# First feed-forward product as three float32r products with the second layernorm's gain and shift folded into the weights and bias, and the edges' centred ReLU moved from VectorE to ScalarE

A Trainium2 kernel in raw Bass, reviewed for correctness before it was run.

## The reference

~~~python
import numpy as np
import jax
import jax.numpy as jnp
def _softmax(x, axis=-1):
    return jax.nn.softmax(x, axis=axis)
def _gelu(x):
    return jax.nn.gelu(x, approximate=True)
def _silu(x):
    return jax.nn.silu(x)
def _sigmoid(x):
    return jax.nn.sigmoid(x)
def _layernorm(x, axis=-1, eps=1e-05):
    m = jnp.mean(x, axis=axis, keepdims=True)
    v = jnp.var(x, axis=axis, keepdims=True)
    return (x - m) / jnp.sqrt(v + eps)
def _scatter_add(tgt, idx, src, axis=0):
    return tgt.at[idx].add(src)
def _segment_sum(src, seg, n):
    return jax.ops.segment_sum(src, seg, n)
kernel_name = 'mk_gnn_preln_d1_gnn_r32_be3610'
def setup_inputs(seed: int=0):
    np.random.seed(seed)
    _w = jnp.asarray
    def _rec_inputs():
        import jax
        import jax.numpy as jnp
        _gk = jax.random.key(seed)
        x = -0.000202 + 1 * jax.random.normal(jax.random.fold_in(_gk, 1), (50000, 128), jnp.float32)
        src = jax.random.randint(jax.random.fold_in(_gk, 2), (25000,), 0, 50000, jnp.int32)
        dst = jnp.minimum((50000 * jax.random.uniform(jax.random.fold_in(_gk, 3), (25000,)) ** 2.0).astype(jnp.int32), 49999)
        _o = jnp.argsort(dst, stable=True)
        src = src[_o]
        dst = dst[_o]
        edge_attr_128 = 4.59472e-05 + 1.00006 * jax.random.normal(jax.random.fold_in(_gk, 11), (25000, 128), jnp.float32)
        return (x, src, dst, edge_attr_128)
    x, src, dst, edge_attr_128 = _rec_inputs()
    def _L0_gnn_setup():
        import jax, jax.numpy as jnp
        import numpy as np
        N = 50000
        E = 625000
        D = 128
        DF = 4 * D
        def layernorm(x, gamma, beta, eps=1e-05):
            mu = jnp.mean(x, axis=-1, keepdims=True)
            var = jnp.var(x, axis=-1, keepdims=True)
            return (x - mu) * jax.lax.rsqrt(var + eps) * gamma + beta
        key = jax.random.key(seed)
        ks = jax.random.split(key, 12)
        s = 1.0 / np.sqrt(D)
        sf = 1.0 / np.sqrt(DF)
        return {'x': jax.random.normal(ks[0], (N, D), jnp.float32), 'edge_index': jax.random.randint(ks[1], (2, E), 0, N, jnp.int32), 'edge_attr': jax.random.normal(ks[2], (E, D), jnp.float32), 'g1': jnp.ones((D,), jnp.float32), 'b1': jnp.zeros((D,), jnp.float32), 'g2': jnp.ones((D,), jnp.float32), 'b2': jnp.zeros((D,), jnp.float32), 'eps_gin': jnp.zeros((), jnp.float32), 'Wg1': jax.random.uniform(ks[3], (D, D), jnp.float32, -s, s), 'bg1': jnp.zeros((D,), jnp.float32), 'Wg2': jax.random.uniform(ks[4], (D, D), jnp.float32, -s, s), 'bg2': jnp.zeros((D,), jnp.float32), 'Wf1': jax.random.uniform(ks[5], (D, DF), jnp.float32, -s, s), 'bf1': jnp.zeros((DF,), jnp.float32), 'Wf2': jax.random.uniform(ks[6], (DF, D), jnp.float32, -sf, sf), 'bf2': jnp.zeros((D,), jnp.float32)}
    _L0_gnn_all = _L0_gnn_setup()
    _L0_gnn_in = {k: v for k, v in _L0_gnn_all.items() if k in ('g1', 'b1', 'g2', 'b2', 'eps_gin', 'Wg1', 'bg1', 'Wg2', 'bg2', 'Wf1', 'bf1', 'Wf2', 'bf2')}
    del _L0_gnn_all
    return {'x': x, 'src': src, 'dst': dst, 'edge_attr_128': edge_attr_128, 'L0_gnn_g1': _L0_gnn_in['g1'], 'L0_gnn_b1': _L0_gnn_in['b1'], 'L0_gnn_g2': _L0_gnn_in['g2'], 'L0_gnn_b2': _L0_gnn_in['b2'], 'L0_gnn_eps_gin': _L0_gnn_in['eps_gin'], 'L0_gnn_Wg1': _L0_gnn_in['Wg1'], 'L0_gnn_bg1': _L0_gnn_in['bg1'], 'L0_gnn_Wg2': _L0_gnn_in['Wg2'], 'L0_gnn_bg2': _L0_gnn_in['bg2'], 'L0_gnn_Wf1': _L0_gnn_in['Wf1'], 'L0_gnn_bf1': _L0_gnn_in['bf1'], 'L0_gnn_Wf2': _L0_gnn_in['Wf2'], 'L0_gnn_bf2': _L0_gnn_in['bf2']}
def reference(x, src, dst, edge_attr_128, L0_gnn_g1, L0_gnn_b1, L0_gnn_g2, L0_gnn_b2, L0_gnn_eps_gin, L0_gnn_Wg1, L0_gnn_bg1, L0_gnn_Wg2, L0_gnn_bg2, L0_gnn_Wf1, L0_gnn_bf1, L0_gnn_Wf2, L0_gnn_bf2):
    import jax
    import jax.numpy as jnp
    def _L0_gnn_ref(x, edge_index, edge_attr, g1, b1, g2, b2, eps_gin, Wg1, bg1, Wg2, bg2, Wf1, bf1, Wf2, bf2):
        import jax, jax.numpy as jnp
        import numpy as np
        N = 50000
        E = 625000
        D = 128
        DF = 4 * D
        def layernorm(x, gamma, beta, eps=1e-05):
            mu = jnp.mean(x, axis=-1, keepdims=True)
            var = jnp.var(x, axis=-1, keepdims=True)
            return (x - mu) * jax.lax.rsqrt(var + eps) * gamma + beta
        src = edge_index[0]
        dst = edge_index[1]
        xn = layernorm(x, g1, b1)
        msg = jax.nn.relu(xn[src] + edge_attr)
        aggr = jax.ops.segment_sum(msg, dst, num_segments=N)
        h = (1.0 + eps_gin) * xn + aggr
        h = jax.nn.relu(h @ Wg1 + bg1) @ Wg2 + bg2
        x = x + h
        xn2 = layernorm(x, g2, b2)
        f = jax.nn.gelu(xn2 @ Wf1 + bf1, approximate=False) @ Wf2 + bf2
        return x + f
    edge_index = jnp.stack([src, dst])
    h = jnp.maximum(_layernorm(x, axis=-1), 0.0)
    x = x + _L0_gnn_ref(h, edge_index, edge_attr_128, L0_gnn_g1, L0_gnn_b1, L0_gnn_g2, L0_gnn_b2, L0_gnn_eps_gin, L0_gnn_Wg1, L0_gnn_bg1, L0_gnn_Wg2, L0_gnn_bg2, L0_gnn_Wf1, L0_gnn_bf1, L0_gnn_Wf2, L0_gnn_bf2)
    return x
_drawn_inputs = setup_inputs
def setup_inputs(seed=0):
    import zlib
    import numpy as np
    out = dict(_drawn_inputs(seed))
    spreads = {'L0_gnn_g1': (1.0, 0.2),
     'L0_gnn_b1': (0.0, 0.418),
     'L0_gnn_g2': (1.0, 0.6),
     'L0_gnn_b2': (0.0, 0.687),
     'L0_gnn_bg1': (0.0, 0.331),
     'L0_gnn_bg2': (0.0, 0.1),
     'L0_gnn_bf1': (0.0, 0.375),
     'L0_gnn_bf2': (0.0, 0.1)}
    factors = {}
    for name, (base, spread) in spreads.items():
        noise = np.random.default_rng([zlib.crc32(name.encode()), seed]).standard_normal(out[name].shape)
        drawn = base * np.exp(spread * noise) if base else spread * noise
        out[name] = jnp.asarray(drawn.astype(out[name].dtype))
    for name, factor in factors.items():
        out[name] = (out[name] * factor).astype(out[name].dtype)
    return out
~~~

## The kernel before

This version passed the check below.

Parts that the change does not touch are left out, as marked.

~~~python
from contextlib import ExitStack
import concourse.bass as bass
from concourse import mybir
ALU = mybir.AluOpType
ACT = mybir.ActivationFunctionType
F32 = mybir.dt.float32
I32 = mybir.dt.int32
BF16 = mybir.dt.bfloat16
P = 128
J = 4
BLOCK = P * J
NODE_TURN = 6
EDGE_TURN = 3
EPS = 1e-5
EDGE_LAG = 3
NODE_LAG = 7
SP_LAG = 9
SUMS_AT = 2
LEAD = 3
class Item:
    def __init__(self, value, unroll, k, rows):
        self.value, self.unroll, self.k, self.rows = value, unroll, k, rows
# ... lines 23 to 60 left out
def edges_beside_nodes(eng, edges, nodes, edge_lag, node_lag, step):
# ... lines 62 to 70 left out
    for t in range(last * NODE_TURN, nodes.count + node_lag):
        peeled(t)
def reached(eng, sem, value):
    if isinstance(value, int) and value <= 0:
        return
    eng.wait_ge(sem, value)
def gnn_kernel(nc, x, edge_attr, edge_cols, dst_rows, g1, b1, g2, b2, eps_gin,
               Wg1, bg1, Wg2, bg2, Wf1, bf1, Wf2, bf2, out):
    N, D = x.shape
    E = edge_attr.shape[0]
    DF = Wf1.shape[1]
    KF = DF // P
    NB, NC = -(-N // BLOCK), -(-E // BLOCK)
    NB_TAIL, NC_TAIL = (N - (NB - 1) * BLOCK) // J, (E - (NC - 1) * BLOCK) // J
    assert LEAD <= EDGE_LAG
    assert D == P and NB_TAIL * J + (NB - 1) * BLOCK == N and NC_TAIL * J + (NC - 1) * BLOCK == E
    NODES, EDGES = Work(NB, NB_TAIL, NODE_TURN), Work(NC, NC_TAIL, EDGE_TURN)
    ZERO_W = 1024
    ZERO_ROWS = 4096
    AGGR_ROWS = -(-(N + BLOCK) // ZERO_W) * ZERO_W
    aggr = nc.dram_tensor("aggr_sums", (AGGR_ROWS, D), F32, kind="Internal").ap()
    FINE_ROWS = 6 * ZERO_ROWS
    ZERO_PARTS = ([(hi - ZERO_ROWS // 2, hi) for hi in range(AGGR_ROWS, AGGR_ROWS - FINE_ROWS, -ZERO_ROWS // 2)]
# ... lines 94 to 96 left out
    with ExitStack() as ctx:
        def sb(name, shape, dt=F32):
            return ctx.enter_context(nc.sbuf_tensor(name, shape, dt))
        def pb(name):
            return ctx.enter_context(nc.psum_tensor(name, [P, J, P], F32))
        def sem(name):
            return ctx.enter_context(nc.semaphore(name))
# ... lines 104 to 121 left out
        b1e_col = sb("b1e_col", [P, 1])
        bg1_col = sb("bg1_col", [P, 1])
        bg1e_col = sb("bg1e_col", [P, 1])
        g2_col = sb("g2_col", [P, 1])
        b2_col = sb("b2_col", [P, 1])
        bf1_col = sb("bf1_col", [P, KF])
        wg1 = sb("wg1", [P, D])
        wg2 = sb("wg2", [P, D])
        wf1 = sb("wf1", [P, DF])
        wf2 = sb("wf2", [P, KF, D])
        o_dst = sb("o_dst", [NC, BLOCK], I32)
        o_high, o_low, o_high_limit, o_low_limit, o_above, o_below, o_bad = (
            sb(f"o_{n}", [NC, 1]) for n in ("high", "low", "high_limit", "low_limit", "above", "below", "bad"))
        o_flag = sb("o_flag", [1, 1], I32)
        e_x, e_attr, e_relu, e_scaled, e_attrb, e_sum, e_msg, e_merged = (
            sb(f"e_{n}", [P, 3, J, D]) for n in ("x", "attr", "relu", "scaled", "attrb", "sum", "msg", "merged"))
        e_cols = sb("e_cols", [P, 3, 2, J], I32)
        e_dst = sb("e_dst", [P, 3, BLOCK], I32)
        e_dstf, e_toward, e_count, e_extra = (
            sb(f"e_{n}", [P, 3, J]) for n in ("dstf", "toward", "count", "extra"))
        e_match = sb("e_match", [P, 3, J * (J + 1) // 2 * P])
        e_index = sb("e_index", [P, 3, J], I32)
        e_stat = sb("e_stat", [P, 3, 2, J, 6])
        e_mom = sb("e_mom", [P, 3, 2, J, 2])
        e_var = sb("e_var", [P, 3, 2, J])
        e_rstd = sb("e_rstd", [P, 3, J])
        n_x, n_h, n_x2b = (sb(f"n_{n}", [P, 6, J, D]) for n in ("x", "h", "x2b"))
        n_aggr, n_relu, n_x2 = (sb(f"n_{n}", [P, 3, J, D]) for n in ("aggr", "relu", "x2"))
        n_z, n_zg, n_in, n_z2, n_out = (sb(f"n_{n}", [P, 2, J, D]) for n in ("z", "zg", "in", "z2", "out"))
        n_inT, n_gT, n_z2T = (sb(f"n_{n}", [P, 2, J, P]) for n in ("inT", "gT", "z2T"))
        n_act = sb("n_act", [P, KF, J, P])
        n_stat = sb("n_stat", [P, 6, 2, J, 6])
        n_mom = sb("n_mom", [P, 6, 2, J, 2])
        n_var, n_rstd = (sb(f"n_{n}", [P, 6, 2, J]) for n in ("var", "rstd"))
        n_stat2 = sb("n_stat2", [P, 6, J, 6])
        n_mom2 = sb("n_mom2", [P, 6, J, 2])
        n_shift, n_var2, n_rstd2, n_shift2 = (
            sb(f"n_{n}", [P, 6, J]) for n in ("shift", "var2", "rstd2", "shift2"))
        p_in, p_g, p_gout, p_z2, p_out, p_merged = (
            pb(f"p_{n}") for n in ("in", "g", "gout", "z2", "out", "merged"))
        p_f = [pb(f"p_f{i}") for i in range(2)]
        (s_edge_param, s_node_param, s_const, s_ones, s_eps, s_scaled_params, s_b1g, s_bias, s_zeros, s_part, s_rows,
         s_order_in, s_bounds, s_order, s_bad, s_flag) = (sem(f"s_{n}") for n in (
             "edge_param", "node_param", "const", "ones", "eps", "scaled_params", "b1g", "bias", "zeros", "part", "rows",
             "order_in", "bounds", "order", "bad", "flag"))
        s_zeroed = [sem(f"s_zeroed{i}") for i in range(len(ZERO_PARTS))]
        q_attr, q_cols, q_dst, q_gather, q_scatter = (
            ring_sems(f"q_{n}", 3) for n in ("attr", "cols", "dst", "gather", "scatter"))
        (s_ecopy, s_etoward, s_estat, s_emom, s_erelu, s_estatu, s_emomu, s_evar0, s_evar, s_erstd,
         s_escaled, s_eattrb, s_esum, s_emsg, s_ematch, s_eextra, s_eindex, s_emm, s_emerged) = (
            sem(f"s_e{n}") for n in (
                "copy", "toward", "stat", "mom", "relu", "statu", "momu", "var0", "var", "rstd",
                "scaled", "attrb", "sum", "msg", "match", "extra", "index", "mm", "merged"))
        q_x, q_aggr, q_out = ring_sems("q_x", 6), ring_sems("q_aggr", 3), ring_sems("q_out", 2)
        (s_nstat, s_nmom, s_nrelu, s_nstatu, s_nmomu, s_nvar0, s_nvar, s_nrstd, s_nshift, s_nz, s_nh,
         s_nzg, s_nin, s_tin, s_inT, s_g, s_gT, s_gout, s_x2, s_stat2, s_mom2, s_var2, s_rstd2,
         s_shift2, s_x2b, s_z2, s_tz2, s_z2T, s_f, s_act, s_fout, s_nout) = (
            sem(f"s_n{n}") for n in (
                "stat", "mom", "relu", "statu", "momu", "var0", "var", "rstd", "shift", "z", "h",
                "zg", "in", "tin", "inT", "g", "gT", "gout", "x2", "stat2", "mom2", "var2", "rstd2",
                "shift2", "x2b", "z2", "tz2", "z2T", "f", "act", "fout", "out"))
        def rows_of(dram, item, work):
            if item.is_number(work.count - 1):
                start = 0
            else:
                start = item.value * (-item.unroll * BLOCK * D) + (dram.shape[0] - BLOCK * (item.k + 1)) * D
            return dram.rearrange("n d -> (n d)")[bass.ds(start, item.rows * J * D)].rearrange(
                "(p j d) -> p j d", j=J, d=D)
        def row(vector, times=None):
            if times is None:
                return vector.unsqueeze(0).to_broadcast([P, D])
            return vector.unsqueeze(0).unsqueeze(0).to_broadcast([P, times, D])
        EDGE_PARAMS = [(g1_row[:], row(g1, J)), (b1_row[:], row(b1, J))]
        NODE_PARAMS = [
# ... lines 196 to 203 left out
        SCATTERED = 16 * J
        MATCH_AT = [sum(J - i for i in range(a)) * P for a in range(J)]
# ... lines 206 to 218 left out
        def _(sp):
# ... lines 220 to 229 left out
            def set_to_zero(parts):
                for part in parts:
                    lo, hi = ZERO_PARTS[part]
                    a = (hi - lo) * D // P // ZERO_W
                    sp.dma_start(aggr[lo:hi, :].rearrange("(p a r) d -> p a (r d)", p=P, a=a),
                                 zeros[:].unsqueeze(1).to_broadcast([P, a, ZERO_W])).then_inc(s_zeroed[part], 16)
            def load_ends(c):
                s = c.slot(3)
# ... lines 238 to 250 left out
            def load_x(b):
# ... lines 252 to 254 left out
                sp.dma_start(n_x[0:b.rows, b.slot(6)], rows).then_inc(q_x[b.slot(6)], 16)
            def step(node, edge, halves, apart):
                if (c := edge(0)) is not None and apart and c.is_number(LEAD):
                    set_to_zero(range(zero_parts_begun(0), len(ZERO_PARTS)))
# ... lines 259 to 266 left out
                if (b := node(SP_LAG)) is not None:
                    rows = rows_of(out, b, NODES)
                    finished, = counts(b, b.at + 1)
                    sp.wait_ge(s_nout, finished)
                    sp.dma_start(rows, n_out[0:b.rows, b.slot(2)]).then_inc(q_out[b.slot(2)], 16)
                if (b := node(SUMS_AT)) is not None:
# ... lines 273 to 288 left out
            for to, frm in EDGE_PARAMS:
                sp.dma_start(to, frm).then_inc(s_edge_param, 16)
            first_chunks(step, *range(1, LEAD - 1))
            with nc.allow_non_contiguous_dma(reason="vectors as columns"):
# ... lines 293 to 302 left out
        def _(pool):
            nc.gpsimd.memset(ident[:], 0.0).then_inc(s_const, 1)
            nc.gpsimd.memset(later[:], 1.0).then_inc(s_const, 1)
            nc.gpsimd.memset(minus_half[:], -0.5).then_inc(s_const, 1)
            nc.gpsimd.iota(spare[:], [[P, J]], base=N, channel_multiplier=1,
                           allow_small_or_imprecise_dtypes=True).then_inc(s_const, 1)
            nc.gpsimd.iota(o_high_limit[:], [[0, 1]], base=N, channel_multiplier=-2 * BLOCK,
                           allow_small_or_imprecise_dtypes=True).then_inc(s_const, 1)
            nc.gpsimd.iota(o_low_limit[:], [[0, 1]], base=AGGR_ROWS - ZERO_ROWS, channel_multiplier=-ZERO_ROWS // 2,
                           allow_small_or_imprecise_dtypes=True).then_inc(s_const, 1)
            pool.wait_ge(s_const, 6)
            nc.gpsimd.affine_select(out=ident[:], in_=ident[:], compare_op=ALU.not_equal, fill=1.0,
                                    base=0, pattern=[[-1, P]], channel_multiplier=1).then_inc(s_const, 1)
            nc.gpsimd.affine_select(out=later[:, 0:P], in_=later[:, 0:P], compare_op=ALU.is_ge, fill=0.0,
                                    base=0, pattern=[[1, P]], channel_multiplier=-1).then_inc(s_const, 1)
            last_node, last_sum, bound = (pool.alloc_register(n) for n in ("last_node", "last_sum", "bound"))
            pool.reg_mov(last_node, N - 2)
# ... lines 320 to 331 left out
            LAST_ZEROED = LEAD + NODE_TURN - 1 - EDGE_LAG
            def step(node, edge, halves, apart):
                if (b := node(2)) is not None:
                    r = b.rows
                    pool.wait_ge(s_nz, b.at + 1)
                    nc.gpsimd.tensor_tensor(n_zg[0:r, b.slot(2)], n_z[0:r, b.slot(2)], g1e_row[0:r],
                                            ALU.mult).then_inc(s_nzg, 1)
                    pool.wait_ge(s_nzg, b.at + 1)
                    pool.wait_ge(q_aggr[b.slot(3)], 16 * (b.uses(3) + 1))
                    reached(pool, s_tin, b.at - 1)
                    nc.gpsimd.tensor_tensor(n_in[0:r, b.slot(2)], n_zg[0:r, b.slot(2)], n_aggr[0:r, b.slot(3)],
                                            ALU.add).then_inc(s_nin, 1)
                if (b := node(4)) is not None:
                    r, s = b.rows, b.slot(6)
# ... lines 346 to 356 left out
                if 0 in halves and (c := edge(2)) is not None:
                    r, s = c.rows, c.slot(3)
                    if c.is_number(0):
                        pool.wait_ge(s_edge_param, 16 * len(EDGE_PARAMS))
                    pool.wait_ge(q_attr[s], 16 * (c.uses(3) + 1))
                    reached(pool, s_esum, c.at - 2)
                    nc.gpsimd.tensor_tensor(e_attrb[0:r, s], e_attr[0:r, s], b1_row[0:r],
                                            ALU.add).then_inc(s_eattrb, 1)
                    pool.wait_ge(s_evar, c.at + 1)
                    nc.gpsimd.tensor_tensor(e_rstd[0:r, s], e_var[0:r, s, 1], minus_half[0:r, 0:J],
                                            ALU.pow).then_inc(s_erstd, 1)
                if 1 in halves and (c := edge(3)) is not None:
                    r, s = c.rows, c.slot(3)
# ... lines 370 to 390 left out
            first_chunks(step, *range(LEAD))
            pool.wait_ge(s_scaled_params, 2)
            branch(pool, EDGE_LAG, 4, step)
        @block.scalar
        def _(act):
            def per_row(to, of, scale, shift, rows):
                for j in range(J):
                    last = nc.scalar.activation(to[0:rows, j, :], of[0:rows, j, :], ACT.Identity,
                                                scale=scale[0:rows, j:j + 1],
                                                bias=shift[0:rows, j:j + 1])
                return last
            def gelu(b, k):
                act.wait_ge(s_f, b.at * KF + (k + 1))
                if k == 0:
                    reached(act, s_fout, b.at)
                nc.scalar.activation(n_act[:, k, :, 0:b.rows], p_f[k % 2][:, :, 0:b.rows],
                                     ACT.Gelu, bias=bf1_col[:, k:k + 1]).then_inc(s_act, 1)
            def hidden(b):
                act.wait_ge(s_g, b.at + 1)
                reached(act, s_gout, b.at - 1)
                nc.scalar.activation(n_gT[:, b.slot(2), :, 0:b.rows], p_g[:, :, 0:b.rows], ACT.Relu,
                                     bias=bg1e_col[:, 0:1]).then_inc(s_gT, 1)
            def step(node, edge, halves, apart):
                for k in range(max(KF, J)):
                    if k < KF and (b := node(6)) is not None:
                        gelu(b, k)
                    if k < J and (b := node(2)) is not None:
                        if k == 0:
                            act.wait_ge(s_nrstd, b.at + 1)
                            reached(act, s_x2, b.at - 5)
                        r = b.rows
                        last = nc.scalar.activation(n_h[0:r, b.slot(6), k, :], n_relu[0:r, b.slot(3), k, :],
                                                    ACT.Identity, scale=n_rstd[0:r, b.slot(6), 0, k:k + 1])
                        if k == J - 1:
                            last.then_inc(s_nh, 1)
                    if k == 1 and (b := node(3)) is not None:
                        hidden(b)
                if (b := node(5)) is not None:
                    act.wait_ge(s_tz2, b.at + 1)
                    reached(act, s_f, (b.at - 1) * KF)
                    nc.scalar.activation(n_z2T[:, b.slot(2), :, 0:b.rows], p_z2[:, :, 0:b.rows], ACT.Identity,
                                         bias=b2_col[:, 0:1], scale=g2_col[:, 0:1]).then_inc(s_z2T, 1)
                if (b := node(2)) is not None:
                    act.wait_ge(s_tin, b.at + 1)
                    reached(act, s_g, b.at - 1)
                    nc.scalar.activation(n_inT[:, b.slot(2), :, 0:b.rows], p_in[:, :, 0:b.rows],
                                         ACT.Identity).then_inc(s_inT, 1)
                if 1 in halves and (c := edge(3)) is not None:
                    act.wait_ge(s_emm, c.at + 1)
                    if not (c.fixed and c.k < 3):
                        act.wait_ge(q_scatter[c.slot(3)], SCATTERED * c.uses(3))
                    nc.scalar.activation(e_merged[0:c.rows, c.slot(3)], p_merged[0:c.rows],
                                         ACT.Identity).then_inc(s_emerged, 1)
                if (b := node(4)) is not None:
                    act.wait_ge(s_shift2, b.at + 1)
                    reached(act, s_tz2, b.at - 1)
                    per_row(n_z2[:, b.slot(2)], n_x2[:, b.slot(3)], n_rstd2[:, b.slot(6)],
                            n_shift2[:, b.slot(6)], b.rows).then_inc(s_z2, 1)
                if (b := node(1)) is not None:
                    act.wait_ge(s_nshift, b.at + 1)
                    reached(act, s_nzg, b.at - 1)
                    per_row(n_z[:, b.slot(2)], n_relu[:, b.slot(3)], n_rstd[:, b.slot(6), 1],
                            n_shift[:, b.slot(6)], b.rows).then_inc(s_nz, 1)
                if 1 in halves and (c := edge(2)) is not None:
                    act.wait_ge(s_esum, c.at + 1)
                    reached(act, s_emm, c.at - 2)
                    nc.scalar.activation(e_msg[0:c.rows, c.slot(3)], e_sum[0:c.rows, c.slot(3)],
                                         ACT.Relu).then_inc(s_emsg, 1)
            first_chunks(step, *range(LEAD))
            act.wait_ge(s_bias, 1)
            branch(act, EDGE_LAG, 6, step)
        @block.vector
        def _(dve):
            nc.vector.memset(zeros[:], 0.0).then_inc(s_zeros, 1)
            nc.vector.memset(ones[:], 1.0).then_inc(s_ones, 1)
            nc.vector.memset(ones_col[:], 1.0).then_inc(s_ones, 1)
            nc.vector.memset(bias_rows[:], 0.0).then_inc(s_rows, 1)
            dve.wait_ge(s_order_in, 16)
            nc.vector.tensor_reduce(o_high[:], o_dst[:], mybir.AxisListType.X, ALU.max).then_inc(s_bounds, 1)
            nc.vector.tensor_reduce(o_low[:], o_dst[:], mybir.AxisListType.X, ALU.min).then_inc(s_bounds, 1)
            dve.wait_ge(s_bounds, 2)
            dve.wait_ge(s_const, 6)
            nc.vector.tensor_tensor(o_above[:], o_high[:], o_high_limit[:], ALU.is_ge).then_inc(s_order, 1)
            nc.vector.tensor_tensor(o_below[:], o_low[:], o_low_limit[:], ALU.is_lt).then_inc(s_order, 1)
            dve.wait_ge(s_order, 2)
            nc.vector.tensor_tensor(o_bad[:], o_above[:], o_below[:], ALU.add).then_inc(s_order, 1)
            dve.wait_ge(s_bad, 1)
            nc.vector.tensor_copy(o_flag[:], p_in[0:1, 0, 0:1]).then_inc(s_flag, 1)
            def prepare_parameters():
                dve.wait_ge(s_node_param, 16 * len(NODE_PARAMS))
                nc.vector.tensor_scalar(eps_col[:], eps_col[:], 1.0, None, ALU.add).then_inc(s_eps, 1)
                dve.wait_ge(s_eps, 1)
                nc.vector.tensor_scalar(b1e_col[:], b1_col[:], eps_col[:, 0:1], None, ALU.mult).then_inc(s_scaled_params, 1)
                nc.vector.tensor_scalar(g1e_row[:], g1_row[:], eps_col[:, 0:1], None, ALU.mult).then_inc(s_scaled_params, 1)
                nc.vector.tensor_copy(bias_part[:, 0], bias_row[:]).then_inc(s_part, 1)
                dve.wait_ge(s_part, 1)
                nc.vector.tensor_tensor(bias_rest[:], bias_row[:], bias_part[:, 0], ALU.subtract).then_inc(s_part, 1)
                dve.wait_ge(s_part, 2)
                nc.vector.tensor_copy(bias_part[:, 1], bias_rest[:]).then_inc(s_part, 1)
                dve.wait_ge(s_part, 3)
                nc.vector.tensor_tensor(bias_row[:], bias_rest[:], bias_part[:, 1], ALU.subtract).then_inc(s_part, 1)
                dve.wait_ge(s_part, 4)
                nc.vector.tensor_copy(bias_part[:, 2], bias_row[:]).then_inc(s_part, 1)
                dve.wait_ge(s_part, 5)
                dve.wait_ge(s_rows, 1)
                for i in range(3):
                    for j in range(J):
                        last = nc.vector.tensor_copy(bias_rows[32 * i:32 * i + 1, :, j, :],
                                                     bias_part[32 * i:32 * i + 1, i])
                last.then_inc(s_rows, 1)
                dve.wait_ge(s_b1g, 1)
                nc.vector.tensor_tensor(bg1e_col[:], p_g[:, 0, 0:1], bg1_col[:], ALU.add).then_inc(s_bias, 1)
            dve.wait_ge(s_const, 8)
            def stats(to, of, rows, done):
                for j in range(J):
                    last = nc.vector.bn_stats(to[0:rows, j, :], of[0:rows, j, :])
                last.then_inc(done, 1)
            def moments(to, of, rows, done):
                for j in range(J):
                    last = nc.vector.bn_aggr(to[0:rows, j, :], of[0:rows, j, :])
                last.then_inc(done, 1)
            def centred_relu(to, of, mom, rows, done):
                for j in range(J):
                    last = nc.vector.tensor_scalar(to[0:rows, j, :], of[0:rows, j, :], mom[0:rows, j, 0:1],
                                                   0.0, ALU.subtract, ALU.max)
                last.then_inc(done, 1)
            def first_variance(var, mom, rows, done):
                nc.vector.tensor_scalar(var[0:rows, 0, :], mom[0:rows, 0, :, 1], EPS, None, ALU.add).then_inc(done, 1)
            def second_variance(var, mom, rows, first, at, done):
                dve.wait_ge(first, at + 1)
                nc.vector.scalar_tensor_tensor(var[0:rows, 1, :], var[0:rows, 0, :], EPS,
                                               mom[0:rows, 1, :, 1], ALU.mult, ALU.add).then_inc(done, 1)
            def shift(node):
                if (b := node(1)) is not None:
                    r, s = b.rows, b.slot(6)
                    dve.wait_ge(s_nrstd, b.at + 1)
                    nc.vector.scalar_tensor_tensor(n_shift[0:r, s], n_mom[0:r, s, 1, :, 0], -1.0, n_rstd[0:r, s, 1],
                                                   ALU.mult, ALU.mult).then_inc(s_nshift, 1)
            def shift2(node):
                if (b := node(4)) is not None:
                    r, s = b.rows, b.slot(6)
                    dve.wait_ge(s_rstd2, b.at + 1)
                    nc.vector.scalar_tensor_tensor(n_shift2[0:r, s], n_mom2[0:r, s, :, 0], -1.0, n_rstd2[0:r, s],
                                                   ALU.mult, ALU.mult).then_inc(s_shift2, 1)
            def relu_stats(node):
                if (b := node(0)) is not None:
                    dve.wait_ge(s_nrelu, b.at + 1)
                    stats(n_stat[:, b.slot(6), 1], n_relu[:, b.slot(3)], b.rows, s_nstatu)
            def relu_stats_done(node):
                if (b := node(0)) is not None:
                    dve.wait_ge(s_nstatu, b.at + 1)
            def relu_moments(node):
                if (b := node(0)) is not None:
                    moments(n_mom[:, b.slot(6), 1], n_stat[:, b.slot(6), 1], b.rows, s_nmomu)
# ... lines 545 to 551 left out
            def first_half(c, node):
# ... lines 553 to 556 left out
                relu_stats(node)
                if c is not None:
                    dve.wait_ge(s_estat, c.at + 1)
                    nc.vector.tensor_copy(e_dstf[0:r, s], e_cols[0:r, s, 1, :]).then_inc(s_ecopy, 1)
                    moments(e_mom[:, s, 0], e_stat[:, s, 0], r, s_emom)
                    dve.wait_ge(s_ecopy, c.at + 1)
                    nc.vector.tensor_tensor(e_toward[0:r, s], spare[0:r], e_dstf[0:r, s],
                                            ALU.subtract).then_inc(s_etoward, 1)
                    dve.wait_ge(s_emom, c.at + 1)
                    centred_relu(e_relu[:, s], e_x[:, s], e_mom[:, s, 0], r, s_erelu)
                relu_stats_done(node)
                shift2(node)
                shift(node)
                relu_moments(node)
                if c is not None:
                    dve.wait_ge(q_dst[s], 16 * (c.uses(3) + 1))
                    reached(dve, s_emm, c.at - 2)
                    for a in range(J):
                        w = (J - a) * P
                        last = nc.vector.scalar_tensor_tensor(
                            e_match[0:r, s, MATCH_AT[a]:MATCH_AT[a] + w], e_dst[0:r, s, a * P:BLOCK],
                            e_dstf[0:r, s, a:a + 1], later[0:r, 0:w], ALU.is_equal, ALU.mult,
# ... lines 579 to 581 left out
            def second_half(c, ending, node):
                if c is not None:
                    s, r = c.slot(3), c.rows
                    dve.wait_ge(s_erelu, c.at + 1)
                    stats(e_stat[:, s, 1], e_relu[:, s], r, s_estatu)
                relu_stats(node)
                if c is not None:
                    dve.wait_ge(s_ematch, c.at + 1)
                    dve.wait_ge(s_etoward, c.at + 1)
                    dve.wait_ge(s_estatu, c.at + 1)
                    nc.vector.scalar_tensor_tensor(e_extra[0:r, s], e_count[0:r, s], 1.5, e_toward[0:r, s],
                                                   ALU.is_gt, ALU.mult).then_inc(s_eextra, 1)
                    moments(e_mom[:, s, 1], e_stat[:, s, 1], r, s_emomu)
                    if not (c.fixed and c.k < 3):
                        dve.wait_ge(q_scatter[s], SCATTERED * c.uses(3))
                    dve.wait_ge(s_eextra, c.at + 1)
                    nc.vector.tensor_tensor(e_index[0:r, s], e_dstf[0:r, s], e_extra[0:r, s],
                                            ALU.add).then_inc(s_eindex, 1)
                    dve.wait_ge(s_emomu, c.at + 1)
                    first_variance(e_var[:, s], e_mom[:, s], r, s_evar0)
                relu_stats_done(node)
                shift2(node)
                relu_moments(node)
                if c is not None:
                    second_variance(e_var[:, s], e_mom[:, s], r, s_evar0, c.at, s_evar)
                    if c.is_number(0):
                        dve.wait_ge(s_edge_param, 16 * len(EDGE_PARAMS))
                    for j in range(J):
                        last = nc.vector.scalar_tensor_tensor(
                            e_scaled[0:r, s, j, :], e_relu[0:r, s, j, :], e_mom[0:r, s, 1, j, 0:1],
                            g1_row[0:r, j, :], ALU.subtract, ALU.mult)
                    last.then_inc(s_escaled, 1)
                variances_of(node, shift)
                if ending is not None:
                    s, r = ending.slot(3), ending.rows
                    dve.wait_ge(s_escaled, ending.at + 1)
                    dve.wait_ge(s_erstd, ending.at + 1)
                    dve.wait_ge(s_eattrb, ending.at + 1)
                    reached(dve, s_emsg, ending.at - 2)
# ... lines 621 to 624 left out
                    last.then_inc(s_esum, 1)
            def step(node, edge, halves, apart):
                first, fifth = node(0), node(4)
                if (b := fifth) is not None:
# ... lines 629 to 632 left out
                    nc.vector.tensor_tensor(n_x2[0:r, b.slot(3)], p_gout[0:r], n_h[0:r, s],
                                            ALU.add).then_inc(s_x2, 1)
                if (b := first) is not None:
                    dve.wait_ge(q_x[b.slot(6)], 16 * (b.uses(6) + 1))
                    stats(n_stat[:, b.slot(6), 0], n_x[:, b.slot(6)], b.rows, s_nstat)
                if (b := node(7)) is not None:
                    r = b.rows
                    dve.wait_ge(s_fout, b.at + 1)
                    if not (b.fixed and b.k < 2):
                        dve.wait_ge(q_out[b.slot(2)], 16 * b.uses(2))
                    nc.vector.tensor_tensor(n_out[0:r, b.slot(2)], p_out[0:r], n_x2b[0:r, b.slot(6)],
                                            ALU.add).then_inc(s_nout, 1)
                if (b := first) is not None:
                    dve.wait_ge(s_nstat, b.at + 1)
# ... lines 647 to 651 left out
                if (b := fifth) is not None:
                    r, s = b.rows, b.slot(6)
                    dve.wait_ge(s_stat2, b.at + 1)
                    nc.vector.tensor_tensor(n_x2b[0:r, s], n_x2[0:r, b.slot(3)], n_x[0:r, s],
                                            ALU.add).then_inc(s_x2b, 1)
                    moments(n_mom2[:, s], n_stat2[:, s], r, s_mom2)
                if (b := first) is not None:
# ... lines 659 to 661 left out
                if (b := fifth) is not None:
                    r, s = b.rows, b.slot(6)
                    dve.wait_ge(s_mom2, b.at + 1)
                    nc.vector.tensor_scalar(n_var2[0:r, s], n_mom2[0:r, s, :, 1], EPS, None,
                                            ALU.add).then_inc(s_var2, 1)
                if 0 in halves or not halves:
                    first_half(edge(1), node)
# ... lines 669 to 671 left out
            prepare_parameters()
            branch(dve, EDGE_LAG, NODE_LAG, step)
        @block.tensor
        def _(pe):
            pe.wait_ge(s_order, 3)
            pe.wait_ge(s_ones, 2)
            nc.tensor.matmul(p_in[0:1, 0, 0:1], o_bad[:], ones_col[0:NC, :], start=True, stop=True).then_inc(s_bad, 1)
            pe.wait_ge(s_scaled_params, 1)
            nc.tensor.matmul(p_g[:, 0, 0:1], wg1[:], b1e_col[:], start=True, stop=True).then_inc(s_b1g, 1)
            pe.wait_ge(s_bias, 1)
            pe.wait_ge(s_const, 8)
            pe.wait_ge(s_rows, 2)
            def add_bias(to, which):
                nc.tensor.matmul(to[:], ones[:], bias_rows[:, which], start=True, stop=False,
                                 skip_group_check=True)
            def first_product(b, ks):
                for k in ks:
                    reached(pe, s_act, b.at * KF + k - 1)
                    nc.tensor.matmul(p_f[k % 2][:, :, 0:b.rows], wf1[:, k * P:(k + 1) * P],
                                     n_z2T[:, b.slot(2), :, 0:b.rows], start=True, stop=True).then_inc(s_f, 1)
            def step(node, edge, halves, apart):
                third, fourth, sixth, seventh = node(2), node(3), node(5), node(6)
                if (b := seventh) is not None:
                    pe.wait_ge(s_z2T, b.at + 1)
                    first_product(b, (0, 1))
                if (b := fourth) is not None:
                    pe.wait_ge(s_inT, b.at + 1)
                    reached(pe, s_gT, b.at)
                    nc.tensor.matmul(p_g[:, :, 0:b.rows], wg1[:], n_inT[:, b.slot(2), :, 0:b.rows],
                                     start=True, stop=True).then_inc(s_g, 1)
                if (b := seventh) is not None:
                    first_product(b, (2, 3))
                if (b := fourth) is not None:
                    reached(pe, s_x2, b.at)
                    add_bias(p_gout, 0)
                    pe.wait_ge(s_gT, b.at + 1)
                    for j in range(J):
                        last = nc.tensor.matmul(p_gout[0:b.rows, j, :], n_gT[:, b.slot(2), j, 0:b.rows], wg2[:],
                                                start=False, stop=True, skip_group_check=True)
                    last.then_inc(s_gout, 1)
                if (b := sixth) is not None:
                    pe.wait_ge(s_z2, b.at + 1)
                    reached(pe, s_z2T, b.at)
                    for j in range(J):
                        last = nc.tensor.transpose(p_z2[:, j, 0:b.rows], n_z2[0:b.rows, b.slot(2), j, :],
                                                   ident[0:b.rows, 0:b.rows])
                    last.then_inc(s_tz2, 1)
                if (b := third) is not None:
                    pe.wait_ge(s_nin, b.at + 1)
                    reached(pe, s_inT, b.at)
                    for j in range(J):
                        last = nc.tensor.transpose(p_in[:, j, 0:b.rows], n_in[0:b.rows, b.slot(2), j, :],
                                                   ident[0:b.rows, 0:b.rows])
                    last.then_inc(s_tin, 1)
                if (b := seventh) is not None:
                    reached(pe, s_nout, b.at)
                    add_bias(p_out, 1)
                    for k in range(KF):
                        pe.wait_ge(s_act, b.at * KF + (k + 1))
                        for j in range(J):
                            last = nc.tensor.matmul(p_out[0:b.rows, j, :], n_act[:, k, j, 0:b.rows], wf2[:, k, :],
                                                    start=False, stop=(k == KF - 1), skip_group_check=True)
                    last.then_inc(s_fout, 1)
                if 0 in halves and (c := edge(3)) is not None:
                    s, r = c.slot(3), c.rows
                    pe.wait_ge(s_ematch, c.at + 1)
                    pe.wait_ge(s_emsg, c.at + 1)
                    reached(pe, s_emerged, c.at)
                    for i in range(J):
# ... lines 741 to 746 left out
_WEIGHTS = ["g1", "b1", "g2", "b2", "eps_gin", "Wg1", "bg1", "Wg2", "bg2", "Wf1", "bf1", "Wf2", "bf2"]
def kernel(**inputs):
# ... lines 749 to 768 left out
    args = [nc.dram_tensor(n, a.shape, _mybir.dt.from_np(a.dtype), kind="ExternalInput").ap()
            for n, a in arrays.items()]
    out = nc.dram_tensor("out_dram", x.shape, _mybir.dt.float32, kind="ExternalOutput").ap()
# ... lines 772 to 775 left out
~~~

## The change

The first feed-forward matmul ran on plain fp32 operands. The new version splits the weights and the transposed activations into float32r high and low parts and sums low×high, high×low and high×high in PSUM, keeping nearly fp32 accuracy at the faster matmul rate. So that ScalarE only copies the transposed rows, g2 is folded into Wf1 and b2·Wf1 into the Gelu bias once at the start. To make room on VectorE for the low-part subtraction, the edges' centred ReLU becomes a ScalarE activation with the negated mean as its bias.

~~~diff
--- before.py
+++ after.py
@@ -4,8 +4,9 @@
 ALU = mybir.AluOpType
 ACT = mybir.ActivationFunctionType
 F32 = mybir.dt.float32
 I32 = mybir.dt.int32
+F32R = mybir.dt.float32r
 BF16 = mybir.dt.bfloat16
 P = 128
 J = 4
 BLOCK = P * J
@@ -127,8 +128,11 @@
         bf1_col = sb("bf1_col", [P, KF])
         wg1 = sb("wg1", [P, D])
         wg2 = sb("wg2", [P, D])
         wf1 = sb("wf1", [P, DF])
+        wf1g = sb("wf1g", [P, DF])
+        wf1_high, wf1_low = (sb(f"wf1_{n}", [P, DF], F32R) for n in ("high", "low"))
+        bf1e_col = sb("bf1e_col", [P, KF])
         wf2 = sb("wf2", [P, KF, D])
         o_dst = sb("o_dst", [NC, BLOCK], I32)
         o_high, o_low, o_high_limit, o_low_limit, o_above, o_below, o_bad = (
             sb(f"o_{n}", [NC, 1]) for n in ("high", "low", "high_limit", "low_limit", "above", "below", "bad"))
@@ -138,8 +142,9 @@
         e_cols = sb("e_cols", [P, 3, 2, J], I32)
         e_dst = sb("e_dst", [P, 3, BLOCK], I32)
         e_dstf, e_toward, e_count, e_extra = (
             sb(f"e_{n}", [P, 3, J]) for n in ("dstf", "toward", "count", "extra"))
+        e_minus = sb("e_minus", [P, 3, J])
         e_match = sb("e_match", [P, 3, J * (J + 1) // 2 * P])
         e_index = sb("e_index", [P, 3, J], I32)
         e_stat = sb("e_stat", [P, 3, 2, J, 6])
         e_mom = sb("e_mom", [P, 3, 2, J, 2])
@@ -147,9 +152,10 @@
         e_rstd = sb("e_rstd", [P, 3, J])
         n_x, n_h, n_x2b = (sb(f"n_{n}", [P, 6, J, D]) for n in ("x", "h", "x2b"))
         n_aggr, n_relu, n_x2 = (sb(f"n_{n}", [P, 3, J, D]) for n in ("aggr", "relu", "x2"))
         n_z, n_zg, n_in, n_z2, n_out = (sb(f"n_{n}", [P, 2, J, D]) for n in ("z", "zg", "in", "z2", "out"))
-        n_inT, n_gT, n_z2T = (sb(f"n_{n}", [P, 2, J, P]) for n in ("inT", "gT", "z2T"))
+        n_inT, n_gT = (sb(f"n_{n}", [P, 2, J, P]) for n in ("inT", "gT"))
+        n_z2T_high, n_z2T_low = (sb(f"n_z2T_{n}", [P, 2, J, P], F32R) for n in ("high", "low"))
         n_act = sb("n_act", [P, KF, J, P])
         n_stat = sb("n_stat", [P, 6, 2, J, 6])
         n_mom = sb("n_mom", [P, 6, 2, J, 2])
         n_var, n_rstd = (sb(f"n_{n}", [P, 6, 2, J]) for n in ("var", "rstd"))
@@ -159,28 +165,28 @@
             sb(f"n_{n}", [P, 6, J]) for n in ("shift", "var2", "rstd2", "shift2"))
         p_in, p_g, p_gout, p_z2, p_out, p_merged = (
             pb(f"p_{n}") for n in ("in", "g", "gout", "z2", "out", "merged"))
         p_f = [pb(f"p_f{i}") for i in range(2)]
-        (s_edge_param, s_node_param, s_const, s_ones, s_eps, s_scaled_params, s_b1g, s_bias, s_zeros, s_part, s_rows,
+        (s_edge_param, s_node_param, s_const, s_ones, s_eps, s_scaled_params, s_b1g, s_b2f, s_wf1, s_bf1, s_bias, s_zeros, s_part, s_rows,
          s_order_in, s_bounds, s_order, s_bad, s_flag) = (sem(f"s_{n}") for n in (
-             "edge_param", "node_param", "const", "ones", "eps", "scaled_params", "b1g", "bias", "zeros", "part", "rows",
+             "edge_param", "node_param", "const", "ones", "eps", "scaled_params", "b1g", "b2f", "wf1", "bf1", "bias", "zeros", "part", "rows",
              "order_in", "bounds", "order", "bad", "flag"))
         s_zeroed = [sem(f"s_zeroed{i}") for i in range(len(ZERO_PARTS))]
         q_attr, q_cols, q_dst, q_gather, q_scatter = (
             ring_sems(f"q_{n}", 3) for n in ("attr", "cols", "dst", "gather", "scatter"))
-        (s_ecopy, s_etoward, s_estat, s_emom, s_erelu, s_estatu, s_emomu, s_evar0, s_evar, s_erstd,
+        (s_ecopy, s_etoward, s_estat, s_emom, s_eminus, s_erelu, s_estatu, s_emomu, s_evar0, s_evar, s_erstd,
          s_escaled, s_eattrb, s_esum, s_emsg, s_ematch, s_eextra, s_eindex, s_emm, s_emerged) = (
             sem(f"s_e{n}") for n in (
-                "copy", "toward", "stat", "mom", "relu", "statu", "momu", "var0", "var", "rstd",
+                "copy", "toward", "stat", "mom", "minus", "relu", "statu", "momu", "var0", "var", "rstd",
                 "scaled", "attrb", "sum", "msg", "match", "extra", "index", "mm", "merged"))
         q_x, q_aggr, q_out = ring_sems("q_x", 6), ring_sems("q_aggr", 3), ring_sems("q_out", 2)
         (s_nstat, s_nmom, s_nrelu, s_nstatu, s_nmomu, s_nvar0, s_nvar, s_nrstd, s_nshift, s_nz, s_nh,
          s_nzg, s_nin, s_tin, s_inT, s_g, s_gT, s_gout, s_x2, s_stat2, s_mom2, s_var2, s_rstd2,
-         s_shift2, s_x2b, s_z2, s_tz2, s_z2T, s_f, s_act, s_fout, s_nout) = (
+         s_shift2, s_x2b, s_z2, s_tz2, s_z2T, s_z2T_low, s_f, s_act, s_fout, s_nout) = (
             sem(f"s_n{n}") for n in (
                 "stat", "mom", "relu", "statu", "momu", "var0", "var", "rstd", "shift", "z", "h",
                 "zg", "in", "tin", "inT", "g", "gT", "gout", "x2", "stat2", "mom2", "var2", "rstd2",
-                "shift2", "x2b", "z2", "tz2", "z2T", "f", "act", "fout", "out"))
+                "shift2", "x2b", "z2", "tz2", "z2T", "z2T_low", "f", "act", "fout", "out"))
         def rows_of(dram, item, work):
             if item.is_number(work.count - 1):
                 start = 0
             else:
@@ -403,9 +409,9 @@
                 act.wait_ge(s_f, b.at * KF + (k + 1))
                 if k == 0:
                     reached(act, s_fout, b.at)
                 nc.scalar.activation(n_act[:, k, :, 0:b.rows], p_f[k % 2][:, :, 0:b.rows],
-                                     ACT.Gelu, bias=bf1_col[:, k:k + 1]).then_inc(s_act, 1)
+                                     ACT.Gelu, bias=bf1e_col[:, k:k + 1]).then_inc(s_act, 1)
             def hidden(b):
                 act.wait_ge(s_g, b.at + 1)
                 reached(act, s_gout, b.at - 1)
                 nc.scalar.activation(n_gT[:, b.slot(2), :, 0:b.rows], p_g[:, :, 0:b.rows], ACT.Relu,
@@ -427,10 +433,10 @@
                         hidden(b)
                 if (b := node(5)) is not None:
                     act.wait_ge(s_tz2, b.at + 1)
                     reached(act, s_f, (b.at - 1) * KF)
-                    nc.scalar.activation(n_z2T[:, b.slot(2), :, 0:b.rows], p_z2[:, :, 0:b.rows], ACT.Identity,
-                                         bias=b2_col[:, 0:1], scale=g2_col[:, 0:1]).then_inc(s_z2T, 1)
+                    nc.scalar.activation(n_z2T_high[:, b.slot(2), :, 0:b.rows], p_z2[:, :, 0:b.rows],
+                                         ACT.Identity).then_inc(s_z2T, 1)
                 if (b := node(2)) is not None:
                     act.wait_ge(s_tin, b.at + 1)
                     reached(act, s_g, b.at - 1)
                     nc.scalar.activation(n_inT[:, b.slot(2), :, 0:b.rows], p_in[:, :, 0:b.rows],
@@ -450,15 +456,24 @@
                     act.wait_ge(s_nshift, b.at + 1)
                     reached(act, s_nzg, b.at - 1)
                     per_row(n_z[:, b.slot(2)], n_relu[:, b.slot(3)], n_rstd[:, b.slot(6), 1],
                             n_shift[:, b.slot(6)], b.rows).then_inc(s_nz, 1)
+                if 0 in halves and (c := edge(1)) is not None:
+                    r, s = c.rows, c.slot(3)
+                    act.wait_ge(s_eminus, c.at + 1)
+                    reached(act, s_escaled, c.at - 2)
+                    for j in range(J):
+                        last = nc.scalar.activation(e_relu[0:r, s, j, :], e_x[0:r, s, j, :], ACT.Relu,
+                                                    bias=e_minus[0:r, s, j:j + 1])
+                    last.then_inc(s_erelu, 1)
                 if 1 in halves and (c := edge(2)) is not None:
                     act.wait_ge(s_esum, c.at + 1)
                     reached(act, s_emm, c.at - 2)
                     nc.scalar.activation(e_msg[0:c.rows, c.slot(3)], e_sum[0:c.rows, c.slot(3)],
                                          ACT.Relu).then_inc(s_emsg, 1)
             first_chunks(step, *range(LEAD))
             act.wait_ge(s_bias, 1)
+            act.wait_ge(s_bf1, 1)
             branch(act, EDGE_LAG, 6, step)
         @block.vector
         def _(dve):
             nc.vector.memset(zeros[:], 0.0).then_inc(s_zeros, 1)
@@ -480,10 +495,13 @@
                 dve.wait_ge(s_node_param, 16 * len(NODE_PARAMS))
                 nc.vector.tensor_scalar(eps_col[:], eps_col[:], 1.0, None, ALU.add).then_inc(s_eps, 1)
                 dve.wait_ge(s_eps, 1)
                 nc.vector.tensor_scalar(b1e_col[:], b1_col[:], eps_col[:, 0:1], None, ALU.mult).then_inc(s_scaled_params, 1)
+                nc.vector.tensor_scalar(wf1g[:], wf1[:], g2_col[:, 0:1], None, ALU.mult).then_inc(s_wf1, 1)
                 nc.vector.tensor_scalar(g1e_row[:], g1_row[:], eps_col[:, 0:1], None, ALU.mult).then_inc(s_scaled_params, 1)
                 nc.vector.tensor_copy(bias_part[:, 0], bias_row[:]).then_inc(s_part, 1)
+                dve.wait_ge(s_wf1, 1)
+                nc.vector.tensor_copy(wf1_high[:], wf1g[:]).then_inc(s_wf1, 1)
                 dve.wait_ge(s_part, 1)
                 nc.vector.tensor_tensor(bias_rest[:], bias_row[:], bias_part[:, 0], ALU.subtract).then_inc(s_part, 1)
                 dve.wait_ge(s_part, 2)
                 nc.vector.tensor_copy(bias_part[:, 1], bias_rest[:]).then_inc(s_part, 1)
@@ -498,8 +516,12 @@
                         last = nc.vector.tensor_copy(bias_rows[32 * i:32 * i + 1, :, j, :],
                                                      bias_part[32 * i:32 * i + 1, i])
                 last.then_inc(s_rows, 1)
                 dve.wait_ge(s_b1g, 1)
+                dve.wait_ge(s_wf1, 2)
+                nc.vector.tensor_tensor(wf1_low[:], wf1g[:], wf1_high[:], ALU.subtract).then_inc(s_wf1, 1)
+                dve.wait_ge(s_b2f, 1)
+                nc.vector.tensor_tensor(bf1e_col[:], p_f[0][:, :, 0], bf1_col[:], ALU.add).then_inc(s_bf1, 1)
                 nc.vector.tensor_tensor(bg1e_col[:], p_g[:, 0, 0:1], bg1_col[:], ALU.add).then_inc(s_bias, 1)
             dve.wait_ge(s_const, 8)
             def stats(to, of, rows, done):
                 for j in range(J):
@@ -531,8 +553,15 @@
                     r, s = b.rows, b.slot(6)
                     dve.wait_ge(s_rstd2, b.at + 1)
                     nc.vector.scalar_tensor_tensor(n_shift2[0:r, s], n_mom2[0:r, s, :, 0], -1.0, n_rstd2[0:r, s],
                                                    ALU.mult, ALU.mult).then_inc(s_shift2, 1)
+            def z2_low(node):
+                if (b := node(5)) is not None:
+                    dve.wait_ge(s_z2T, b.at + 1)
+                    reached(dve, s_f, (b.at - 1) * KF)
+                    nc.vector.tensor_tensor(n_z2T_low[:, b.slot(2), :, 0:b.rows], p_z2[:, :, 0:b.rows],
+                                            n_z2T_high[:, b.slot(2), :, 0:b.rows],
+                                            ALU.subtract).then_inc(s_z2T_low, 1)
             def relu_stats(node):
                 if (b := node(0)) is not None:
                     dve.wait_ge(s_nrelu, b.at + 1)
                     stats(n_stat[:, b.slot(6), 1], n_relu[:, b.slot(3)], b.rows, s_nstatu)
@@ -562,11 +591,13 @@
                     dve.wait_ge(s_ecopy, c.at + 1)
                     nc.vector.tensor_tensor(e_toward[0:r, s], spare[0:r], e_dstf[0:r, s],
                                             ALU.subtract).then_inc(s_etoward, 1)
                     dve.wait_ge(s_emom, c.at + 1)
-                    centred_relu(e_relu[:, s], e_x[:, s], e_mom[:, s, 0], r, s_erelu)
+                    nc.vector.tensor_scalar(e_minus[0:r, s], e_mom[0:r, s, 0, :, 0], -1.0, None,
+                                            ALU.mult).then_inc(s_eminus, 1)
                 relu_stats_done(node)
                 shift2(node)
+                z2_low(node)
                 shift(node)
                 relu_moments(node)
                 if c is not None:
                     dve.wait_ge(q_dst[s], 16 * (c.uses(3) + 1))
@@ -600,8 +631,9 @@
                     dve.wait_ge(s_emomu, c.at + 1)
                     first_variance(e_var[:, s], e_mom[:, s], r, s_evar0)
                 relu_stats_done(node)
                 shift2(node)
+                z2_low(node)
                 relu_moments(node)
                 if c is not None:
                     second_variance(e_var[:, s], e_mom[:, s], r, s_evar0, c.at, s_evar)
                     if c.is_number(0):
@@ -677,23 +709,30 @@
             pe.wait_ge(s_ones, 2)
             nc.tensor.matmul(p_in[0:1, 0, 0:1], o_bad[:], ones_col[0:NC, :], start=True, stop=True).then_inc(s_bad, 1)
             pe.wait_ge(s_scaled_params, 1)
             nc.tensor.matmul(p_g[:, 0, 0:1], wg1[:], b1e_col[:], start=True, stop=True).then_inc(s_b1g, 1)
+            for k in range(KF):
+                last = nc.tensor.matmul(p_f[0][:, k, 0:1], wf1[:, k * P:(k + 1) * P], b2_col[:], start=True, stop=True)
+            last.then_inc(s_b2f, 1)
             pe.wait_ge(s_bias, 1)
+            pe.wait_ge(s_wf1, 3)
             pe.wait_ge(s_const, 8)
             pe.wait_ge(s_rows, 2)
             def add_bias(to, which):
                 nc.tensor.matmul(to[:], ones[:], bias_rows[:, which], start=True, stop=False,
                                  skip_group_check=True)
             def first_product(b, ks):
                 for k in ks:
                     reached(pe, s_act, b.at * KF + k - 1)
-                    nc.tensor.matmul(p_f[k % 2][:, :, 0:b.rows], wf1[:, k * P:(k + 1) * P],
-                                     n_z2T[:, b.slot(2), :, 0:b.rows], start=True, stop=True).then_inc(s_f, 1)
+                    products = ((wf1_low, n_z2T_high), (wf1_high, n_z2T_low), (wf1_high, n_z2T_high))
+                    for i, (weights, z2T) in enumerate(products):
+                        last = nc.tensor.matmul(p_f[k % 2][:, :, 0:b.rows], weights[:, k * P:(k + 1) * P],
+                                                z2T[:, b.slot(2), :, 0:b.rows], start=(i == 0), stop=(i == 2))
+                    last.then_inc(s_f, 1)
             def step(node, edge, halves, apart):
                 third, fourth, sixth, seventh = node(2), node(3), node(5), node(6)
                 if (b := seventh) is not None:
-                    pe.wait_ge(s_z2T, b.at + 1)
+                    pe.wait_ge(s_z2T_low, b.at + 1)
                     first_product(b, (0, 1))
                 if (b := fourth) is not None:
                     pe.wait_ge(s_inT, b.at + 1)
                     reached(pe, s_gT, b.at)
@@ -710,9 +749,9 @@
                                                 start=False, stop=True, skip_group_check=True)
                     last.then_inc(s_gout, 1)
                 if (b := sixth) is not None:
                     pe.wait_ge(s_z2, b.at + 1)
-                    reached(pe, s_z2T, b.at)
+                    reached(pe, s_z2T_low, b.at)
                     for j in range(J):
                         last = nc.tensor.transpose(p_z2[:, j, 0:b.rows], n_z2[0:b.rows, b.slot(2), j, :],
                                                    ident[0:b.rows, 0:b.rows])
                     last.then_inc(s_tz2, 1)
~~~

## The check

The check is the build for the chip, then a run in the instruction-level simulator with its race detector on. The run must end, and the outputs must be finite and agree with the reference within bounds. The ways it can end:

A. it passes
B. a data race: two accesses to the same memory (SBUF, PSUM or DRAM) that nothing orders, a PSUM bank conflict among them
C. a semaphore race: a wait that different increments can meet, or an increment or clear that is not ordered with a wait and can change what the wait sees
D. deadlock or hang: instructions wait on each other for ever, whether the build finds the cycle, the simulator stops, or the run times out
E. NaN or inf turns up in an output or on the way
F. wrong values: finite, but they differ from the reference by more than the check allows
G. a read of memory that was never written or still holds another tile's data, or an access out of bounds
H. the build refuses the kernel: no space, an operand or instruction that the hardware rules do not allow, or a check of the builder such as low-precision accumulation
I. the chip stops the program with an error

## The review, before the run

**Folding.** (z·g2 + b2)·Wf1 + bf1 equals z·(g2·Wf1) + (b2·Wf1 + bf1). `wf1` has D on partitions, so scaling by `g2_col[:, 0:1]` is right. The four start=True matmuls into `p_f[0][:, k, 0:1]` share a bank. Each clears only written-bits, not data, and nothing accumulates there, as with the existing transposes. `p_f[0][:, :, 0]` is [P, 4], matching `bf1_col` because KF = J = 4.

**Setup order.**
- PE waits `s_scaled_params` 1, which follows VectorE's wait on all of `NODE_PARAMS`, so `wf1` and `b2_col` are loaded.
- `s_wf1` counts 1, 2, 3 from VectorE alone. PE waits for 3.
- VectorE reads `p_f[0]` before the instruction that raises `s_bias`. PE waits `s_bias` before `first_product` writes that bank.
- ScalarE waits `s_bf1` before any Gelu.
- PE issues the `s_b2f` matmuls before it waits `s_bias`, so there is no cycle.

**`p_z2`, two readers.** ScalarE reads first. `z2_low` waits `s_z2T` at b.at+1 before its own read, so the two never overlap in the bank. PE's next transposes wait `s_z2T_low` at b.at, which covers both readers.

**`n_z2T_high` / `n_z2T_low`, two slots.** Block b overwrites block b−2, whose products end at s_f = (b−1)·4. Both writers wait for that value. PE waits `s_z2T_low` b.at+1, which implies the high part.

**New VectorE wait inside a step.** `z2_low` for node(5) needs this step's ScalarE copy, hence PE's node(5) transposes. Ahead of those lie:
- node(6) products, using the previous step's low part;
- node(3) work, needing `s_x2` from the start of this VectorE step;
- the gelus.

None needs anything VectorE does after `z2_low`. `z2_low` sits beside `shift2` in both halves, so it runs once per node step, including steps without edges.

**Edge ReLU.** The chain is gather, stats, `s_emom`, `e_minus`, `s_eminus`, ScalarE, `s_erelu`, `second_half`.
- `e_relu` has three slots. Chunk c waits `s_escaled` ≥ c−2, the last read of chunk c−3.
- `e_minus` cannot be overwritten early, because `second_half` waits `s_erelu` before the next chunk begins.
- Any reuse of `e_x` keyed to `s_erelu` or a later semaphore still holds, since ScalarE raises it after reading. The gather's own wait is not shown.
- When both halves share a step, ScalarE issues `e_relu` before `e_msg`. The reverse would deadlock, since VectorE needs `s_erelu` before it can raise `s_esum`.

**Product loop.** Three matmuls use start on i==0 and stop on i==2, with `s_f` raised on the last. There are still four increments per block, so every `KF` count holds. The innermost widths are 128 and, in the tail, 84.

**Space.** The visible tensors plus estimates of the omitted ones come to about 193 KiB per partition. The change adds about 10 KiB: three 2 KiB weight tensors, a 4 KiB ring and small columns. That is about 203 KiB, against the roughly 208 KiB usable given in the Trainium skill, "SBUF — State Buffer". PSUM stays at eight banks. Five semaphores are new, and the name lists match the variable lists in order.

**Numerics.** If writing float32r rounds, the low part carries the residual and only low×low is lost. If it does not round in the simulator, low is zero. ReLU(x − mean) is unchanged.

**Least trust.** VectorE takes float32r tensors as inputs in `nc.vector.tensor_tensor(wf1_low[:], wf1g[:], wf1_high[:], ALU.subtract)` and in `z2_low`. The matmul operands are all written as float32r, which is the careful form, but the build might object to that dtype as an elementwise input. The tight SBUF total comes next.

A 77%, B 4%, C 1%, D 4%, E 1%, F 3%, G 1%, H 8%, I 1%

Forecast: A

## The result

The version passed the check.

## Which parts matter

Each of these was run through the same check:

- the change without its part at lines 454 to 502 (from `if 1 in halves and (c := edge(2)) is not None:`) of the kernel before: deadlocked ("DeadlockException: Deadlock detected! / simulate(): machine quiescent with 31 timeline(s) still parked — deadlock: /   core 0 I-1093: parked on SemWait { wait: SyncWait { sync_type: semaphore, id: 162, ant_name: Some("s_evar"), wait_mode: sem_ge_imm, wait_value: Some(1), wait_reg: None }, receive_overhead_ns: 35 }")

## Why

**The run with a part left out.** Counting from the printed hunks, lines 454 to 502 take in the ScalarE block that writes `e_relu`, the wait on `s_bf1`, and VectorE's building of `wf1g`, `wf1_high`, `wf1_low` and `bf1e_col`. What stays is VectorE's `e_minus`, which replaces the edges' call of `centred_relu`, so no printed line raises `s_erelu` any more.

- The holder, in code order: `second_half` starts with `dve.wait_ge(s_erelu, c.at + 1)`, and `second_variance`, which raises `s_evar`, comes later in the same function.
- The waiter: GpSimd's `pool.wait_ge(s_evar, c.at + 1)`. The message gives `wait_value: Some(1)`, so `c.at` is 0: the first chunk.

VectorE waits for `s_erelu`, and GpSimd waits for VectorE. In the full change ScalarE closes the chain with `last.then_inc(s_erelu, 1)`. The same run also removes all three increments that `pe.wait_ge(s_wf1, 3)` needs. That wait cannot be met either, but the message as printed does not name it, and the run does not test the two causes separately.

**Position of the ReLU on ScalarE.** It stands before `e_msg`. `e_msg` waits for `s_esum`, which VectorE raises at the end of `second_half`, after its `s_erelu` wait. With the two blocks swapped, a step holding both halves would deadlock, if `ending` there is `edge(2)`; that call is left out. Not run.

**`e_relu` slots.** Writer and reader are now on different engines. `reached(act, s_escaled, c.at - 2)` holds chunk c until chunk c−3 has been scaled, which fits three slots. If `ending` is `edge(2)`, the same order also follows from VectorE's `dve.wait_ge(s_escaled, ending.at + 1)`, which comes before the next chunk's `e_minus`, so leaving out the explicit wait need not give a race. Not run.

**`p_z2`, with a second reader.** `z2_low` waits for `s_z2T` at b.at+1, so ScalarE has finished reading. PE's next transposes wait with `reached(pe, s_z2T_low, b.at)`. Had the old `s_z2T` stayed there, the bank would rest on `pe.wait_ge(s_z2T_low, b.at + 1)` for node(6), the block before, which stands earlier in the same PE step. Not run.

**The rings of two.** Block b replaces block b−2, whose products end at s_f = (b−1)·4. Both writers use `reached(..., s_f, (b.at - 1) * KF)`. This holds because `last.then_inc(s_f, 1)` stands outside the loop of three matmuls. One increment per matmul would give 12 per block and let Gelu read partial sums. Not run.

**The new wait inside VectorE's step.** `z2_low` needs PE's transposes of node(5). Ahead of them PE's node(3) work needs `s_x2`, which VectorE raises at the top of the same step, and node(6) needs the low part from the step before. No cycle follows.

**Setup.** VectorE issues the read of `p_f[0]` ahead of the instruction that raises `s_bias`. PE waits for `s_bias` before `first_product` writes that bank.

**Numbers.** Scaling `wf1` per partition by `g2_col` and adding b2·Wf1 to the bias is exact algebra. Keeping `bf1_col` in Gelu would drop a term of spread about 0.687 × 0.051 × √128 ≈ 0.4. Not run.

**Not settled.** The pass shows that the build takes float32r as VectorE inputs and that SBUF has room. It does not show whether the simulator rounds float32r writes. If it does not, the low parts are zero and two of the three products added only zeros.

## On a chip

Nothing shown says how the chip rounds a float32r write or multiplies such operands, so the accuracy of the three-product split remains open there. The `s_z2T` wait matters on the chip too: the Trainium skill's "PSUM — Partial Sum Buffer" says that ScalarE and VectorE reading one bank and quadrant at once is an error, even read against read.

## The review in hindsight

The forecast was right. The step that the run with a part left out bears on is following the edge chain to its end: "`e_minus`, `s_eminus`, ScalarE, `s_erelu`, `second_half`". That run, which left out this ScalarE block and the weight setup, parks a wait on `s_evar` for the first chunk, which `second_half` raises after its `s_erelu` wait. The check on the order of `e_relu` and `e_msg` on ScalarE was also the right one for work moved between engines.

The place of least trust, float32r tensors as VectorE inputs, was a fair doubt that no printed line could close; the build accepted them. The SBUF total rested partly on estimates of omitted tensors; the pass shows that the tensors fit, not that the figure is exact. No real flaw shows.

## What to carry to other kernels

When work moves from one engine to another, list every semaphore the old instruction raised and find its new raiser; the run that left out the new raiser, with the weight setup, deadlocked with a wait for the first chunk unmet. Orders that the old engine's own waits gave, such as reuse of a ring slot, then need an order through semaphores between the two engines, by a wait of their own or through other waits that can be traced. When a PSUM bank gains a second reader, the writer must be ordered after both readers, and the two readers must be ordered as well where they touch the same quadrant, since the chip treats simultaneous reads by two engines there as a collision.
